# A change to a kernel

A Trainium2 kernel in raw Bass. Each change is traced through the code before it is run; then its result is given, and at the end why.

## The inputs

From the reference program:

~~~python
kernel_name = 'mk_seq_postln_d4_jaxref_r8_10c649'
~~~

The reference program's inputs, by name, type and shape:

~~~text
L0_attn_x: float32 [2, 512, 256]
L0_attn_wq: float32 [256, 256]
L0_attn_wk: float32 [256, 256]
L0_attn_wv: float32 [256, 256]
L0_attn_wu: float32 [256, 256]
L0_attn_wo: float32 [256, 256]
L0_ffn_Wg: float32 [8, 256, 256]
L0_ffn_Wu: float32 [8, 256, 256]
L0_ffn_Wd: float32 [8, 256, 256]
L0_ffn_Ga: float32 [2, 256, 64]
L0_ffn_Gb: float32 [2, 64, 256]
L0_ffn_Ua: float32 [2, 256, 64]
L0_ffn_Ub: float32 [2, 64, 256]
L0_ffn_Da: float32 [2, 256, 64]
L0_ffn_Db: float32 [2, 64, 256]
L0_ffn_Wr: float32 [256, 8]
L0_ffn_temperature: float32 [1]
L1_attn_w_q: float32 [256, 2048]
L1_attn_w_kv: float32 [256, 1024]
L1_attn_w_dense: float32 [2048, 256]
L1_ffn_wg: float32 [32, 256]
L1_ffn_w1: float32 [32, 256, 96]
L1_ffn_v1: float32 [32, 256, 96]
L1_ffn_w2: float32 [32, 96, 256]
L2_attn_W_kvD: float32 [64, 256]
L2_attn_W_qD: float32 [64, 256]
L2_attn_W_kU: float32 [128, 64]
L2_attn_W_vU: float32 [256, 64]
L2_attn_W_qU: float32 [128, 64]
L2_attn_W_rk: float32 [128, 256]
L2_attn_W_rq: float32 [128, 64]
L2_attn_W_o: float32 [256, 256]
L2_ffn_w_up_q: int32 [1024, 256]
L2_ffn_w_up_scale: float32 [1024, 4]
L2_ffn_b_up: float32 [1024]
L2_ffn_w_up_lora_a: float32 [256, 16]
L2_ffn_w_up_lora_b: float32 [16, 1024]
L2_ffn_w_down_q: int32 [256, 1024]
L2_ffn_w_down_scale: float32 [256, 16]
L2_ffn_b_down: float32 [256]
L2_ffn_w_down_lora_a: float32 [1024, 16]
L2_ffn_w_down_lora_b: float32 [16, 256]
L3_attn_Wq: float32 [256, 2048]
L3_attn_Wk: float32 [256, 2048]
L3_attn_Wv: float32 [256, 2048]
L3_attn_Wo: float32 [2048, 256]
L3_attn_lambda_q1: float32 [64]
L3_attn_lambda_k1: float32 [64]
L3_attn_lambda_q2: float32 [64]
L3_attn_lambda_k2: float32 [64]
L3_attn_gn_weight: float32 [2048]
L3_attn_gn_bias: float32 [2048]
L3_ffn_w1: float32 [704, 256]
L3_ffn_w2: float32 [704, 256]
L3_ffn_w3: float32 [256, 704]
~~~

## The kernel

This version passes the check below. Parts that the changes do not touch are left out, as marked.

~~~python
import math
from contextlib import ExitStack
import concourse.bass as bass
from concourse import mybir
P = 128
F32 = mybir.dt.float32
BF16 = mybir.dt.bfloat16
I32 = mybir.dt.int32
F32R = mybir.dt.float32r
ALU = mybir.AluOpType
ACT = mybir.ActivationFunctionType
AX = mybir.AxisListType
D = 256
NT = 8
T = NT * P
DC = D // P
BATCH = 2
SEQ = T // BATCH
HALF = 512
QT = SEQ // P
LN_EPS = 1e-5
def ds(k):
    return bass.ds(k, 1)
class Env:
    pass
class Steps:
    def __init__(self, sem, base=0):
        self.sem, self.base, self.n = sem, base, 0
    def add(self, instruction):
        instruction.then_inc(self.sem, 1)
        self.n += 1
        return self.base + self.n
    def wait(self, eng):
        eng.wait_ge(self.sem, self.base + self.n)
    def do(self, eng, instruction):
        self.add(instruction)
        self.wait(eng)
class Stage:
    def __init__(self, nc, name):
        self.nc, self.name, self.stack = nc, name, ExitStack()
    def __enter__(self):
        self.stack.__enter__()
        return self
    def __exit__(self, *a):
        return self.stack.__exit__(*a)
# ... lines 46 to 52 stand in the diff
        return self.stack.enter_context(self.nc.sbuf_tensor(f"{self.name}_{name}", shape, dt))
    def sem(self, name):
        return self.nc.alloc_semaphore(f"{self.name}_{name}")
def product3(nc, out, stationary, moving, start, stop):
    (s_hi, s_lo), (m_hi, m_lo) = stationary, moving
    nc.tensor.matmul(out, s_hi, m_hi, start=start, stop=False)
    nc.tensor.matmul(out, s_hi, m_lo, start=False, stop=False)
    return nc.tensor.matmul(out, s_lo, m_hi, start=False, stop=stop)
def in_pairs(eng, n, turn):
    for slot in range(2):
        turn(slot, slot, True, n == 2)
    if n > 4:
        with eng.Fori(1, n // 2 - 1) as i:
            for slot in range(2):
                turn(i * 2 + slot, slot, False, False)
    if n > 2:
        for slot in range(2):
            turn(n - 2 + slot, slot, False, True)
def keep_busy(nc, env, bank, n):
    for _ in range(n):
        nc.tensor.matmul(bank, env.identb[:], env.blank[:], start=True, stop=True)
def clear_rows(nc, env):
    for b in range(4):
        last = nc.tensor.matmul(env.bank[4 + b], env.identb[:], env.blank[:], start=True, stop=False)
    return last
class Closing:
    VECTOR_TILES = (6, 7)
    def __init__(self, nc, env, name, st, out, whole, projected, first_bank=0, parts=True, carried=False):
        self.nc, self.env, self.out, self.whole, self.projected = nc, env, out, whole, projected
        self.parts, self.carried = parts, carried
        self.added = None if carried else st.sem("added")
        self.bank = env.bank[first_bank:first_bank + 4]
        self.stats = st.sb("stats", [P, NT, 6])
        self.moments = st.sb("moments", [P, NT, 2])
        self.deviation = st.sb("deviation", [P, NT])
        self.rstd = st.sb("rstd", [P, NT])
# ... lines 89 to 103 left out
    def vector(self, dve):
        nc, env, x_tok = self.nc, self.env, self.env.x_tok
# ... lines 106 to 137 left out
        if self.out is None:
            for half in range(2):
                cols = slice(half * HALF, (half + 1) * HALF)
                if self.whole:
                    dve.wait_ge(self.transposed, 2 * half + 2)
                    nc.vector.tensor_copy(env.x_feat[:, 1, cols], self.bank[2 * half + 1]).then_inc(self.whole_copied, 1)
                for c in range(DC) if self.parts else ():
                    dve.wait_ge(self.high_copied, 2 * half + c + 1)
                    nc.vector.tensor_tensor(env.x_lo[:, c, cols], env.x_feat[:, c, cols] if self.whole else self.bank[2 * half + c],
                                            env.x_hi[:, c, cols].bitcast(F32), ALU.subtract).then_inc(self.low_made, 1)
    def scalar(self, act):
        nc, env, x_tok = self.nc, self.env, self.env.x_tok
# ... lines 150 to 160 left out
        norm(0)
        root(2)
        norm(1)
        norm(2)
        root(3)
        if self.out is None:
            for half in range(2):
                cols = slice(half * HALF, (half + 1) * HALF)
                if self.whole:
                    act.wait_ge(self.transposed, 2 * half + 1)
                    nc.scalar.activation(env.x_feat[:, 0, cols], self.bank[2 * half], ACT.Copy).then_inc(self.feat_copied, 1)
                    act.wait_ge(self.feat_copied, half + 1)
                for c in range(DC) if self.parts else ():
                    if not self.whole:
                        act.wait_ge(self.transposed, 2 * half + c + 1)
                    elif c == 1:
                        act.wait_ge(self.whole_copied, half + 1)
                    nc.scalar.activation(env.x_hi[:, c, cols], env.x_feat[:, c, cols] if self.whole else self.bank[2 * half + c],
                                         ACT.Copy).then_inc(self.high_copied, 1)
    def tensor(self, pe, waiting=True):
        if self.out is None:
            for half in range(2):
                if half and waiting:
                    keep_busy(self.nc, self.env, self.bank[3], 6)
                self.wait_normed(pe, 4 * half + 4)
                for c in range(DC):
                    for i in range(4):
                        last = self.nc.tensor.transpose(self.bank[2 * half + c][:, i * P:(i + 1) * P],
                                                        self.env.x_tok[:, 4 * half + i, c * P:(c + 1) * P], self.env.ident[:])
                    last.then_inc(self.transposed, 1)
            if waiting:
                keep_busy(self.nc, self.env, self.env.bank[7], 8)
    def sync(self, sp):
        if self.out is not None:
            for q in range(NT // 2):
                self.wait_normed(sp, 2 * q + 2)
# ... lines 197 to 203 stand in the diff
        h_hi, h_lo = (st.sb(f"h_{n}", [P, SLOTS, T], F32R) for n in ("hi", "lo"))
        if not exact_w:
            w_hi, w_lo = (st.sb(f"w_{n}", [P, SLOTS, D], F32R) for n in ("hi", "lo"))
        h_high, w_high, h_split, w_split, used = (st.sem(n) for n in ("h_high", "w_high", "h_split", "w_split", "used"))
        projected = st.sem("projected")
# ... lines 209 to 215 stand in the diff
        @block.tensor
        def _(pe):
            def product(k, t):
                tok, slot, stop = slice(t * P, (t + 1) * P), k % SLOTS, t % 2 == 1 and k == nk - 1
                if exact_w:
                    nc.tensor.matmul(close.acc(t), h_hi[:, slot, tok], w[:, k], start=False, stop=False)
                    return nc.tensor.matmul(close.acc(t), h_lo[:, slot, tok], w[:, k], start=False, stop=stop)
                return product3(nc, close.acc(t), (h_hi[:, slot, tok], h_lo[:, slot, tok]), (w_hi[:, slot], w_lo[:, slot]),
# ... lines 224 to 229 stand in the diff
                for t in range(NT):
                    if t % 4 == 0:
                        pe.wait_ge(h_split, 2 * k + t // 4 + 1)
                    mm = product(k, t)
                mm.then_inc(used, 1)
            if not exact_w:
                pe.wait_ge(w_split, nk)
            for t in range(NT):
                for k in range(nk - TAIL, nk):
                    if t % 4 == 0:
                        pe.wait_ge(h_split, 2 * k + t // 4 + 1)
                    mm = product(k, t)
                if t % 2:
                    mm.then_inc(projected, 1)
            close.tensor(pe)
        @block.gpsimd
        def _(pool):
            if not exact_w:
                for k in range(nk):
                    pool.wait_ge(w_high, k + 1)
                    wait_slot(pool, k)
                    nc.gpsimd.tensor_tensor(w_lo[:, k % SLOTS], w[:, k, :], w_hi[:, k % SLOTS].bitcast(F32),
                                            ALU.subtract).then_inc(w_split, 1)
        @block.vector
        def _(dve):
            for k in range(nk):
                wait_slot(dve, k)
                for half in range(2):
                    dve.wait_ge(h_high, 2 * k + half + 1)
                    nc.vector.tensor_tensor(h_lo[:, k % SLOTS, half_cols(half)], hidden[:, k, half_cols(half)],
                                            h_hi[:, k % SLOTS, half_cols(half)].bitcast(F32), ALU.subtract).then_inc(h_split, 1)
            close.vector(dve)
        @block.scalar
        def _(act):
            for k in range(nk):
                wait_slot(act, k)
                if not exact_w:
                    nc.scalar.activation(w_hi[:, k % SLOTS], w[:, k, :], ACT.Copy).then_inc(w_high, 1)
                for half in range(2):
                    nc.scalar.activation(h_hi[:, k % SLOTS, half_cols(half)], hidden[:, k, half_cols(half)], ACT.Copy).then_inc(h_high, 1)
# ... lines 270 to 279 left out
        self.nc, self.env, self.name = nc, env, name
# ... lines 281 to 287 left out
        self.sem = {n: nc.alloc_semaphore(f"{self.name}_{n}") for n in self.SEMS}
# ... lines 289 to 304 left out
        sp.dma_start(t["before"][:], src["const_before"]).then_inc(self.sem["small_loaded"], 16)
# ... lines 306 to 367 left out
class LatentContext(Prefetch):
    H, R, BLOCK = 1024, 16, 64
    HC = H // P
    SHAPES = {"ctx": ([P, DC, T], F32), "wo_t": ([P, DC, D], F32), "up_at": ([R, D], F32), "up_b": ([R, H], F32),
              "down_at": ([R, H], F32), "down_b": ([R, D], F32), "b_up": ([P, HC], F32), "b_down": ([P, D], F32)}
# ... lines 373 to 429 left out
class TernaryPrefetch(Prefetch):
    H = 704
    HC = -(-H // P)
    LAST = H - (HC - 1) * P
    EPS = 1e-8
    SHAPES = {"w1": ([P, DC, H], F32), "w2": ([P, DC, H], F32), "w3": ([P, HC, D], F32),
              "above": ([P, HC, D], F32),
              "row_sum": ([P, 3], F32), "thr": ([P, 2, 3], F32), "ones": ([P, P], F32)}
    SEMS = ("w_loaded0", "w_loaded1", "w_loaded2", "filled", "summed", "total_made", "thr_made", "compared", "quantised")
# ... lines 439 to 444 left out
    def fill(self, pool):
        self.nc.gpsimd.memset(self.t["ones"][:], 1.0).then_inc(self.sem["filled"], 1)
        pool.wait_ge(self.sem["filled"], 1)
        self.nc.gpsimd.memset(self.t["w3"][self.LAST:P, self.HC - 1, :], 0.0).then_inc(self.sem["filled"], 1)
# ... lines 449 to 467 left out
    def quantise(self, pool, i, c, n):
# ... lines 469 to 472 left out
        if n:
            pool.wait_ge(self.sem["quantised"], n)
# ... lines 475 to 480 left out
        nc.gpsimd.tensor_tensor(parts, raw, above, ALU.subtract).then_inc(self.sem["quantised"], 1)
    def load(self, sp):
        H, HC, LAST = self.H, self.HC, self.LAST
# ... lines 484 to 486 left out
        sp.dma_start(t[:, 0:HC - 1, :], w[0:(HC - 1) * P, :].rearrange("(c p) d -> p c d", p=P)).then_inc(self.sem["w_loaded2"], 16)
        sp.dma_start(t[0:LAST, HC - 1, :], w[(HC - 1) * P:H, :]).then_inc(self.sem["w_loaded2"], 16)
def linear_attention(nc, env, pre, nxt):
    bank, x_tok, ident, src = env.bank, env.x_tok, env.ident, env.src
    HEADS, HD = 16, 16
    with Stage(nc, "linatt") as st:
# ... lines 493 to 502 left out
        o_hi, o_lo = (st.sb(f"o_{n}", [P, DC, T], F32R) for n in ("hi", "lo"))
        table = st.sb("table", [P, 1])
        kv = st.sb("kv", [P, BATCH, DC, P])
        norm = st.sb("norm", [P, NT * HEADS])
        rnorm = st.sb("rnorm", [P, NT * HEADS])
        causal_f32 = st.sb("causal_f32", [P, P])
        with ExitStack() as inner:
            sem = lambda n: nc.alloc_semaphore(f"linatt_{n}")
            feat_loaded = [sem(f"feat_loaded{i}") for i in range(2)]
            x_loaded, blanked = sem("x_loaded"), sem("blanked")
            const_loaded = sem("const_loaded")
            const_made = sem("const_made")
            w_loaded = [sem(f"w_loaded{i}") for i in range(3)]
            part_high, part_low = sem("part_high"), sem("part_low")
            q_made = sem("q_made")
            q_read = sem("q_read")
            kv_made = sem("kv_made")
            kv_read = sem("kv_read")
            u_made = sem("u_made")
            u_read = sem("u_read")
            outer_made = sem("outer_made")
            outer_read = sem("outer_read")
            o_made = sem("o_made")
            squared = sem("squared")
            summed = sem("head_summed")
            rooted = sem("head_rooted")
            scaled = sem("scaled")
            gated = sem("gated")
            vec = sem("vec")
            o_transposed = sem("o_transposed")
            o_high, o_low = sem("o_high"), sem("o_low")
            inverted, u_scaled, projected = sem("head_inverted"), sem("u_scaled"), sem("projected")
            acc = lambda t: bank[4 + t // 2][:, t % 2 * D:(t % 2 + 1) * D]
            close = Closing(nc, env, "fin0", st, env.out if env.last == 1 else None, True, projected)
            o_pair = lambda b: bank[b]
            o_of = lambda t: bank[t // 2][:, t % 2 * D:(t % 2 + 1) * D]
            of_heads = lambda a: a.rearrange("p (h e) -> p h e", e=HD)
# ... lines 540 to 546 stand in the diff
                for half in range(2):
                    for c in range(DC):
                        sp.dma_start(env.x_feat[:, c, half_cols(half)], feat[:, c, half_cols(half)]).then_inc(feat_loaded[half], 16)
                sp.dma_start(x_tok[:], src["L0_attn_x"].rearrange("b (t p) d -> p (b t) d", p=P)).then_inc(x_loaded, 16)
                if nxt:
                    nxt.load(sp)
                close.sync(sp)
            @block.gpsimd
            def _(pool):
                nc.gpsimd.memset(env.blank[:], 0.0).then_inc(blanked, 1)
                pool.dma_start(env.ident[:], src["const_ident"]).then_inc(const_loaded, 16)
                pool.dma_start(causal_f32[:], src["const_causal"]).then_inc(const_loaded, 16)
                pool.dma_start(env.head_mask[:], src["const_head_mask"]).then_inc(const_loaded, 16)
                nc.gpsimd.memset(env.eps[:], LN_EPS).then_inc(const_made, 1)
                pool.wait_ge(const_loaded, 48)
                nc.gpsimd.tensor_copy(env.identb[:], env.ident[:]).then_inc(const_made, 1)
                nc.gpsimd.tensor_copy(env.causal[:], causal_f32[:]).then_inc(const_made, 1)
                pool.wait_ge(u_read, NT)
                for half in range(2):
                    pool.wait_ge(inverted, half + 1)
                    for t in range(4 * half + 1, 4 * half + 4):
                        nc.gpsimd.tensor_tensor(of_heads(u_tok[:, t, :]), of_heads(u_tok[:, t, :]), rnorm_of(t), ALU.mult).then_inc(u_scaled, 1)
            jobs = [("x", c, 0) if n == 0 else ("w", c, 0) for c in range(DC) for n in range(2)]
            jobs += [("x", c, 1) for c in range(DC)] + [("w", c, 1) for c in range(DC)] + [("o", 0, 0)]
            W_HALF = 2 * D
            def part(kind, c, i, parts):
                if kind == "x":
                    return (env.x_feat, env.x_hi, env.x_lo)[parts][:, c, half_cols(i)]
                if kind == "w":
                    return (w_in, w_hi, w_lo)[parts][:, c, i * W_HALF:(i + 1) * W_HALF]
                return (wo_in, wo_hi, wo_lo)[parts][:]
            @block.tensor
            def _(pe):
                pe.wait_ge(blanked, 1)
                for _ in range(14):
                    nc.tensor.matmul(bank[7], env.blank[:, 0:P], env.blank[:], start=True, stop=True)
                x_parts = lambda c, cols: (env.x_hi[:, c, cols], env.x_lo[:, c, cols])
# ... lines 584 to 764 left out
    def __init__(self, nc, env, st, name, ch, groups, load_inc, wb_slots, scaled_slots, w_nat=None, w_loaded=None, parts=True):
        self.nc, self.env, self.CH, self.K, self.groups, self.load_inc = nc, env, ch, 2 * ch, groups, load_inc
# ... lines 767 to 920 left out
        nc, env = self.nc, self.env
# ... lines 922 to 970 left out
def golden_experts(nc, env, pre, nxt):
    bank, x_feat, ident, src = env.bank, env.x_feat, env.ident, env.src
    E, F, R, NL = 8, 256, 64, 2
    FC = F // P
# ... lines 975 to 977 left out
    with Stage(nc, "golden") as st:
        w_router, temperature, before, lora_at, lora_b = (pre.t[n] for n in ("w_router", "temperature", "before", "lora_at", "lora_b"))
        small_loaded, lora_loaded = pre.sem["small_loaded"], pre.sem["lora_loaded"]
        inv_temp = st.sb("inv_temp", [P, 1])
        ge = GatedExperts(nc, env, st, "golden", FC, E, 32, 2, 4, pre.t["w_nat"], [pre.sem["w_loaded0"], pre.sem["w_loaded1"]])
# ... lines 983 to 1000 left out
        sem = lambda n: nc.alloc_semaphore(f"golden_{n}")
# ... lines 1002 to 1007 left out
        block = st.block()
# ... lines 1009 to 1118 left out
        def _(dve):
# ... lines 1120 to 1157 left out
            def merge(job):
                i, e = job // NL, job % NL
                whole = down_w[:, e * FC:(e + 1) * FC, :] if i == 2 else low_w[:, e, i]
                dve.wait_ge(lora_made, job + 1)
                dve.wait_ge(*((down_loaded, 16) if i == 2 else (low_loaded, 64)))
                whole = whole.rearrange("p c f -> p (c f)")
                nc.vector.tensor_tensor(whole, whole, bank[LORA_BANK[job]], ALU.add).then_inc(merged, 1)
# ... lines 1165 to 1182 left out
    for b, chunks in CAUSAL_BANKS:
        for kt, at in chunks:
            for qt in range(kt, QT):
                last = nc.tensor.transpose(env.bank[b][:, at + (qt - kt) * P:at + (qt - kt + 1) * P],
                                           probs(qt)[:, kt * P:(kt + 1) * P], env.ident[:])
        last.then_inc(made, 1)
def grouped_attention(nc, env, pre, nxt):
    bank, x_feat, src = env.bank, env.x_feat, env.src
    HEADS, GROUPS, HD = 16, 4, 128
    HPG = HEADS // GROUPS
    UNITS = HPG * BATCH
    JOBS = HPG * 2 + 2 + 2
    SCALE = HD ** -0.5
    with Stage(nc, "gqa") as st:
        w_dense = st.sb("w_dense", [P, HEADS, D])
        ctx = st.sb("ctx", [P, HEADS, T])
        wq_g, wk_g, wv_g = (pre.t[n] for n in ("wq_g", "wk_g", "wv_g"))
        wq_hi, wq_lo, wk_hi, wk_lo = (pre.t[n] for n in ("wq_hi", "wq_lo", "wk_hi", "wk_lo"))
        w_loaded, w_split = pre.sem["w_loaded"], pre.sem["w_split"]
        with Stage(nc, "gqa_att") as at:
            q_hi, q_lo = (at.sb(f"q_{n}", [P, HPG, T], F32R) for n in ("hi", "lo"))
            k_hi, k_lo = (at.sb(f"k_{n}", [P, T], F32R) for n in ("hi", "lo"))
            v_hi, v_lo = (at.sb(f"v_{n}", [P, NT, HD], F32R) for n in ("hi", "lo"))
            PACKED = QT * (QT + 1) // 2 * P
            probs = at.sb("probs", [P, 2, PACKED])
            pt_hi, pt_lo = (at.sb(f"pt_{n}", [P, PACKED], F32R) for n in ("hi", "lo"))
            row = lambda s, qt: probs[:, s, qt * (qt + 1) // 2 * P:(qt + 1) * (qt + 2) // 2 * P]
            turned = [slice(0, 4 * P), slice(4 * P, 7 * P), slice(7 * P, 10 * P)]
            turned_bank = [bank[4], bank[5][:, 0:3 * P], bank[7][:, 0:3 * P]]
            neg_max = at.sb("neg_max", [P, 2, QT])
            row_sum = at.sb("row_sum", [P, 2, QT])
            inv_sum = at.sb("inv_sum", [P, 2, QT])
            sem = lambda n: nc.alloc_semaphore(f"gqa_{n}")
            dense_loaded = sem("dense_loaded")
            proj_made, proj_high, proj_low = sem("proj_made"), sem("proj_high"), sem("proj_low")
            scores_made, maxed, exped = sem("scores_made"), sem("maxed"), sem("exped")
# ... lines 1219 to 1225 stand in the diff
            job_bank = lambda j: bank[j] if j < EARLY else bank[(4, 5, 7)[j % 3]]
            @block.sync
            def _(sp):
                sp.dma_start(w_dense[:], src["L1_attn_w_dense"].rearrange("(h p) n -> p h n", p=P)).then_inc(dense_loaded, 16)
                with sp.Fori(0, GROUPS - 1) as i:
                    sp.wait_ge(proj_made, i * JOBS + JOBS)
                    pre.load(sp, i + 1)
                sp.wait_ge(dense_loaded, 16)
            @block.gpsimd
            def _(pool):
                def normalise(g, u):
                    s = u % 2
                    pool.wait_ge(inverted, g * UNITS + (u + 1))
                    for qt in range(QT):
                        tile = row(s, qt)
                        last = nc.gpsimd.tensor_tensor(tile, tile, inv_sum[:, s, qt:qt + 1].to_broadcast([P, (qt + 1) * P]), ALU.mult)
                    last.then_inc(probs_ready, 1)
                with pool.Fori(0, GROUPS - 1) as g:
                    for u in range(UNITS):
                        if 2 <= u < 6:
                            pre.split_part(pool, g + 1, u - 2)
                        normalise(g, u)
                for u in range(UNITS):
                    normalise(GROUPS - 1, u)
            @block.tensor
            def _(pe):
                def project(g, j):
                    kind, h, half = jobs[j]
                    cols = slice(half * HALF, (half + 1) * HALF)
                    out = job_bank(j)
                    if j >= 6:
                        pe.wait_ge(proj_low, g * JOBS + (j - 2))
                    if kind == "v":
                        for i in range(4):
                            t = half * 4 + i
                            for c in range(DC):
# ... lines 1262 to 1434 left out
        finish_layer(nc, env, "fin2", HEADS, ctx, w_dense, out=env.out if env.last == 3 else None, nxt=nxt)
def top8_experts(nc, env, pre, nxt):
# ... lines 1437 to 1441 left out
    with Stage(nc, "top8") as work:
        if True:
            w_router, small_loaded = pre.t["w_router"], pre.sem["small_loaded"]
# ... lines 1445 to 1450 left out
            ge = GatedExperts(nc, env, work, "top8", CH, GROUPS, 64, CH, 2 * CH, pre.t["w_nat"],
                              [pre.sem["w_loaded0"], pre.sem["w_loaded1"]], parts=False)
# ... lines 1453 to 1463 left out
            def _(sp):
# ... lines 1465 to 1478 left out
                for g in range(GROUPS - 1):
                    if g + 2 < GROUPS:
                        sp.wait_ge(ge.w_split, (g + 1) * CH)
                        pre.load_group(sp, g + 2, g % 2)
# ... lines 1483 to 1555 left out
def latent_attention(nc, env, pre, nxt):
# ... lines 1557 to 1565 left out
    HIGH, LOW = 0, 1
    K_PARTS, Q_PARTS = (HIGH, LOW, HIGH, LOW), (HIGH, LOW, LOW, HIGH)
    STAGED = 16 * len(K_PARTS) * 2
    WIDE = 2 * TILE
    packed = [0, SEQ, SEQ + 3 * P, SEQ + 5 * P]
    PACKED = SEQ + 6 * P
    W = lambda n: src[f"L2_attn_W_{n}"]
    with Stage(nc, "mla") as st:
        ctx = nxt.t["ctx"]
        with Stage(nc, "mla_att") as at:
            w_t, cos, sin = (pre.t[n] for n in ("w_t", "cos", "sin"))
            w_loaded, table_loaded = pre.sem["w_loaded"], pre.sem["table_loaded"]
            latent = at.sb("latent", [P, T])
            latent_scale = at.sb("latent_scale", [P, 1])
            table = at.sb("table", [P, 1])
            parts = at.sb("parts", [P, 2, 2, 2, T], F32R)
            k_feat = at.sb("k_feat", [P, 2, T], F32R)
            q_own = at.sb("q_own", [P, 2, PAIR, T], F32R)
            v_pad = at.sb("v_pad", [P, NT, HEADS, WIDE])
            inv = at.sb("inv", [P, 2, SEQ])
            probs = at.sb("probs", [P, 2, QT, SEQ])
            by_cos, by_sin, turned = probs[:, 0, 0:2, :], probs[:, 0, 2:4, :], probs[:, 1, 0:2, :]
            probs_t = at.sb("probs_t", [P, PUNITS, PACKED])
            neg_max = at.sb("neg_max", [P, 2, QT])
            zeroed = at.sem("zeroed")
            v_filled = at.sem("v_filled")
            scale_made = at.sem("scale_made")
            latent_made, latent_read = at.sem("latent_made"), at.sem("latent_read")
            rope_made, nope_made = at.sem("rope_made"), at.sem("nope_made")
            by_tables, added, rope_high, nope_high = (at.sem(n) for n in ("by_tables", "added", "rope_high", "nope_high"))
            rope_low, nope_low = at.sem("rope_low"), at.sem("nope_low")
            v_made, v_read = at.sem("v_made"), at.sem("v_read")
            first_staged, staged = at.sem("first_staged"), [at.sem("staged0"), at.sem("staged1")]
            first_q_staged = [at.sem("first_q_staged0"), at.sem("first_q_staged1")]
            q_staged = [at.sem("q_staged0"), at.sem("q_staged1")]
            second_q_staged = at.sem("second_q_staged")
# ... lines 1602 to 1608 stand in the diff
            ORDER, WITH = (0, 2, 1, 3), (2, 2, 3, 4)
            context_bank = lambda p: bank[6 if p % 2 else 3]
            PIECES = ((0, (0, 3)), (0, (1, 2)), (1, (0, 3)), (1, (1, 2)))
            LAG = 3
            half_cols = lambda half: slice(half * HALF, (half + 1) * HALF)
            def stage_k(eng, p, cols, made, kinds=(0, 1)):
                for kind in kinds:
                    for part in range(4):
                        to, at_row = part * 32 + kind * 16, p * 16
                        eng.dma_start(k_feat[to:to + 16, p % 2, cols].bitcast(F32),
                                      parts[at_row:at_row + 16, 0, kind, K_PARTS[part], cols].bitcast(F32)).then_inc(made, 16)
            def stage_q(eng, p, j, cols, made, kinds=(0, 1)):
                for kind in kinds:
                    for part in range(4):
                        to, at_row = part * 32 + kind * 16 + 8 * j, p * 16 + 8 * j
                        eng.dma_start(q_own[to:to + 8, p % 2, j, cols].bitcast(F32),
                                      parts[at_row:at_row + 8, 1, kind, Q_PARTS[part], cols].bitcast(F32)).then_inc(made, 16)
            @block.sync
            def _(sp):
                nxt.load(sp)
                for half in range(2):
                    for kind, low in enumerate((nope_low, rope_low)):
                        sp.wait_ge(low, 2 * half + 1)
                        stage_k(sp, 0, half_cols(half), first_staged if half == 0 else staged[0], (kind,))
                stage_k(sp, 1, slice(0, T), staged[1])
                for p in range(2, PAIRS):
                    sp.wait_ge(scores_made, (p - 1) * PUNITS * QT)
                    stage_k(sp, p, slice(0, T), staged[p % 2])
            @block.tensor
            def _(pe):
                pe.wait_ge(w_loaded, 16)
                for half in range(2):
                    for c in range(DC):
                        last = nc.tensor.matmul(bank[4 + half], w_t[:, 0, c, :], x_feat[:, c, half_cols(half)], start=c == 0, stop=c == 1)
                    last.then_inc(latent_made, 1)
                for half in range(2):
# ... lines 1645 to 1860 left out
def four_bit_ffn(nc, env, pre, nxt):
    bank, x_tok, src = env.bank, env.x_tok, env.src
    H, BLOCK, HC = pre.H, pre.BLOCK, pre.HC
    W = lambda n: src[f"L2_ffn_{n}"]
    ctx, wo_t, down_at, down_b, b_up, b_down = (pre.t[n] for n in ("ctx", "wo_t", "down_at", "down_b", "b_up", "b_down"))
    with Stage(nc, "q4") as st:
        down_t = st.sb("down_t", [P, HC, D])
        hidden = st.sb("hidden", [P, HC, T])
        with Stage(nc, "q4_up") as up:
# ... lines 1870 to 1873 left out
            down_q = up.sb("down_q", [P, HC, D])
            down_scale = up.sb("down_scale", [P, HC, D])
# ... lines 1876 to 1918 left out
            def _(pe):
# ... lines 1920 to 1930 left out
                for hc in range(HC):
# ... lines 1932 to 1953 left out
            def _(act):
                act.wait_ge(pre.sem["wo_loaded"], 16)
# ... lines 1956 to 1962 left out
                for j, (hc, half) in enumerate(jobs):
                    act.wait_ge(hidden_made, j + 1)
                    nc.scalar.activation(hidden[:, hc, half * HALF:(half + 1) * HALF], bank[4 + j % 4], ACT.Relu,
                                         bias=b_up[:, hc:hc + 1]).then_inc(hidden_read, 1)
            @block.vector
            def _(dve):
# ... lines 1969 to 1971 left out
                up_deq = pre.up_parts()[0]
                dve.wait_ge(pre.sem["up_scaled"], 4)
                for j in range(4):
                    dve.wait_ge(pre.sem["up_lora_made"], j + 1)
# ... lines 1976 to 1982 left out
        finish_layer(nc, env, "fin5", HC, hidden, down_t, out=env.out if env.last == 6 else None, whole=False)
def differential_attention(nc, env, pre, nxt):
# ... lines 1985 to 1991 left out
    with Stage(nc, "diff") as st:
# ... lines 1993 to 2024 left out
            for t in range(ACT_TILES[0]):
                n = h * NT + t
                last = nc.vector.tensor_scalar(ctx_tok[:, t, h, :], ctx_tok[:, t, h, :], mean[:, n:n + 1], var[:, n:n + 1],
                                               ALU.subtract, ALU.mult)
            last.then_inc(normed, 1)
        def normalise_by_scalar(h):
            nc.scalar.wait_ge(vec[h // EARLY_HEADS], 9)
            for t in ACT_TILES:
                n = h * NT + t
                last = nc.scalar.activation(ctx_tok[:, t, h, :], ctx_tok[:, t, h, :], ACT.Identity,
                                            scale=var[:, n:n + 1], bias=spread[:, n:n + 1])
            last.then_inc(normed_act, 1)
        with Stage(nc, "diff_att") as at:
            lam_in = [ctx_tok[:, NT - 1, HEADS - 2 + i // 2, (i % 2) * DH:(i % 2 + 1) * DH] for i in range(4)]
            lam_prod = ctx_tok[:, NT - 1, HEADS - 3].rearrange("p (i d) -> p i d", d=DH)
            lam_dot = at.sb("lam_dot", [P, 2])
            neg_lam = at.sb("neg_lam", [P, 1])
            w, w_hi, w_lo = (pre.t[n] for n in ("w", "w_hi", "w_lo"))
            w_split = pre.sem["w_split"]
            wv_hi, wv_lo = (at.sb(f"wv_{n}", [P, DC, 2 * HD], F32R) for n in ("hi", "lo"))
            raw_v = lambda c: w[:, :, 2, c, :]
            q_hi, q_lo, k_hi, k_lo = (at.sb(n, [P, T], F32R) for n in ("q_hi", "q_lo", "k_hi", "k_lo"))
            v_tok = env.x_feat[:].rearrange("p h (t e) -> p h t e", e=HD)
            probs = at.sb("probs", [P, QT, 2, SEQ])
            mixed = at.sb("mixed", [P, 2, QT, SEQ])
            mixed_t = at.sb("mixed_t", [P, 2, QT, SEQ])
            neg_max = at.sb("neg_max", [P, QT, 2])
            row_sum = at.sb("row_sum", [P, QT, 2])
            inv_sum = at.sb("inv_sum", [P, TURN, QT, 2])
            ratio = at.sb("ratio", [P, QT])
            sem = at.sem
            lam_loaded, lam_steps, lam_exped = sem("lam_loaded"), sem("lam_steps"), sem("lam_exped")
            k_made, v_made, q_made, v_read = sem("k_made"), sem("v_made"), sem("q_made"), sem("v_read")
            v_rounded, v_split = sem("v_rounded"), sem("v_split")
            k_high_made, k_low_made = sem("k_high_made"), sem("k_low_made")
            q_high_made, q_low_made = sem("q_high_made"), sem("q_low_made")
            scores_made, maxed, exped = sem("scores_made"), sem("maxed"), sem("exped")
# ... lines 2062 to 2068 stand in the diff
            v_bank = lambda job: bank[4 + job] if isinstance(job, int) and job < 2 else bank[7]
            @block.sync
            def _(sp):
                for i, n in enumerate(("q1", "k1", "q2", "k2")):
                    sp.dma_start(lam_in[i], src[f"L3_attn_lambda_{n}"].partition_broadcast(P)).then_inc(lam_loaded, 16)
                sp.dma_start(gn_raw[:], src["L3_attn_gn"]).then_inc(gn_loaded, 16)
                sp.dma_start(wo[:], src["L3_attn_Wo"].rearrange("(h p) n -> p h n", p=P)).then_inc(gn_loaded, 16)
                with sp.Fori(0, PAIRS - 1) as i:
                    for slot in range(2):
                        sp.wait_ge(q_made, i * TURN + (slot + 3))
                        sp.wait_ge(v_split, i * DC + DC)
                        pre.load_head(sp, i * 2 + (slot + 2), slot)
                sp.wait_ge(gn_loaded, 32)
            @block.gpsimd
            def _(pool):
                def split_v(pair):
                    both = lambda a, c: a[:, c].rearrange("p (h e) -> p h e", h=2)
                    for c in range(DC):
                        nc.gpsimd.tensor_tensor(both(wv_hi, c), raw_v(c), pre.t["zeros"][:].to_broadcast([P, 2, HD]),
                                                ALU.add).then_inc(v_rounded, 1)
                    for c in range(DC):
                        pool.wait_ge(v_rounded, pair * DC + (c + 1))
                        nc.gpsimd.tensor_tensor(both(wv_lo, c), raw_v(c), both(wv_hi, c).bitcast(F32), ALU.subtract).then_inc(v_split, 1)
                split_v(0)
                with pool.Fori(0, PAIRS - 1) as i:
                    for slot in range(2):
                        pool.wait_ge(q_made, i * TURN + (slot + 3))
                        pre.split_head(pool, i * 2 + (slot + 2), slot, i * 48 + 96)
                    pool.wait_ge(v_made, i * TURN + TURN)
                    pool.wait_ge(mixed_made, i * TURN + (TURN - 1))
                    split_v(i + 1)
            @block.tensor
            def _(pe):
                def project_kq(unit, u, j, out):
                    slot, b = u % 2, u // 2 % 2
                    cols = slice(b * HALF, (b + 1) * HALF)
                    for c in range(DC):
# ... lines 2106 to 2493 left out
                    nc.scalar.activation(w_hi[:, h], wo[:, h], ACT.Copy, scale=gn[:, 0, h:h + 1]).then_inc(w_high, 1)
                weights(0)
                weights(1)
                for h in range(HEADS):
                    if h == 5:
                        root(1)
                    if h == HEADS - 1:
                        act.wait_ge(shift_summed, HEADS)
                        nc.scalar.activation(shift_hi[:], shift_row[:, 1], ACT.Copy).then_inc(shift_high, 1)
                    if h >= 2:
                        act.wait_ge(used, h - 1)
                    for half in range(2):
                        n = 2 * h + half
                        act.wait_ge(feat_made, n + 1)
                        nc.scalar.activation(h_hi[:, h % 2, half * HALF:(half + 1) * HALF], bank[n % 4], ACT.Copy).then_inc(h_high, 1)
                    if h + 2 < HEADS:
                        normalise_by_scalar(h + 2)
                        weights(h + 2)
                    if nxt and 1 <= h < TOTAL_AT:
                        nxt.sum_up(act, h - 1)
                close.scalar(act)
            @block.sync
            def _(sp):
                if nxt:
                    nxt.load(sp)
                close.sync(sp)
            no.close_block()
def ternary_ffn(nc, env, pre, nxt):
    bank = env.bank
    H, HC, LAST = pre.H, pre.HC, pre.LAST
    rows = lambda c: P if c < HC - 1 else LAST
    with Stage(nc, "tern") as st:
        w_in_t, w3_t = (pre.t["w1_t"], pre.t["w2_t"]), pre.t["w3_t"]
        gate = st.sb("gate", [P, 2, HALF])
        hidden = st.sb("hidden", [P, HC, T])
        table = st.sb("table", [P, 1])
# ... lines 2530 to 2536 stand in the diff
                    pre.quantise(pool, 2, c, 2 * DC + c)
            @block.vector
            def _(dve):
                nc.vector.memset(hidden[LAST:P, HC - 1, :], 0.0)
                for j in range(2 * HC):
                    hc, half, s = j // 2, j % 2, j % 2
                    r = rows(hc)
                    dve.wait_ge(gated, j + 1)
                    dve.wait_ge(x2_made, j + 1)
                    nc.vector.tensor_tensor(hidden[0:r, hc, half * HALF:(half + 1) * HALF], gate[0:r, s, :],
                                            bank[4 + 2 * s + 1][0:r, :], ALU.mult).then_inc(multiplied, 1)
            @block.tensor
            def _(pe):
                pe.wait_ge(pre.sem["quantised"], 2 * DC)
                for j in range(2 * HC):
                    hc, half, s = j // 2, j % 2, j % 2
                    r = rows(hc)
                    if j >= 2:
                        pe.wait_ge(multiplied, j - 1)
                    for i, made in ((0, x1_made), (1, x2_made)):
                        for c in range(DC):
                            for n, part in enumerate((env.x_hi, env.x_lo)):
                                last = nc.tensor.matmul(bank[4 + 2 * s + i][0:r, :], w_in_t[i][:, c, hc * P:hc * P + r],
                                                        part[:, c, half * HALF:(half + 1) * HALF], start=c + n == 0, stop=c + n == 2)
                        last.then_inc(made, 1)
            @block.scalar
            def _(act):
                nc.scalar.activation(table[:], env.eps[:], ACT.Sigmoid)
                for j in range(2 * HC):
                    hc, s = j // 2, j % 2
                    r = rows(hc)
                    act.wait_ge(x1_made, j + 1)
# ... lines 2569 to 2575 stand in the diff
    env.src, env.out, env.last = src, out.rearrange("b s d -> (b s) d"), last
    with ExitStack() as keep:
        sb = lambda n, shape, dt=F32: keep.enter_context(nc.sbuf_tensor(n, shape, dt))
        env.x_tok = sb("x_tok", [P, NT, D])
        env.x_feat = sb("x_feat", [P, DC, T])
        start = nc.sbuf_base
        env.x_hi = sb("x_hi", [P, DC, T], F32R)
        env.x_lo = sb("x_lo", [P, DC, T], F32R)
        behind, nc.sbuf_base = nc.sbuf_base, start
        env.x_raw = nc.alloc_sbuf_tensor("x_raw", [P, 2, DC, T], F32)
        assert nc.sbuf_base == behind
        env.ident = sb("ident", [P, P])
        env.head_mask = sb("head_mask", [P, P])
        env.identb = sb("identb", [P, P], BF16)
        env.causal = sb("causal", [P, P], BF16)
        env.eps = sb("eps", [P, 1])
        env.blank = sb("blank", [P, HALF], BF16)
        env.psum = keep.enter_context(nc.psum_tensor("psum", [P, 8, 512], F32))
        env.bank = [env.psum[:, i, :] for i in range(8)]
        top = nc.sbuf_top
        sizes = [p.size() if p else 0 for p in PREFETCH] + [0]
        ahead = [p(nc, env, f"ahead{i}") if p else None for i, p in enumerate(PREFETCH)] + [None]
        for i, layer in enumerate(LAYERS[:last]):
            nxt = ahead[i + 1] if i + 1 < last else None
            if nxt:
                if i + 1 == len(LAYERS) - 1 or (i + 1) % 2 == 0:
                    nxt.place(top)
                else:
                    nxt.place(top - max(sizes[i], sizes[i + 2]))
            alive = [p.low for p in (ahead[i], nxt) if p and (p is not nxt or i + 1 not in LATE)]
            nc.sbuf_top = min(alive + [top])
            with nc.cleanup_on_exit():
                layer(nc, env, ahead[i], nxt)
LAYERS = [linear_attention, golden_experts, grouped_attention, top8_experts, latent_attention, four_bit_ffn, differential_attention,
          ternary_ffn]
PREFETCH = [None, GoldenPrefetch, GroupedPrefetch, TopPrefetch, LatentPrefetch, LatentContext, DifferentialPrefetch, TernaryPrefetch]
LATE = {3, 7}
LAST = 8
# ... lines 2614 to 2629 left out
def layouts(inputs):
# ... lines 2631 to 2638 left out
    a["L0_ffn_lora_at"] = twice(np.stack([a.pop(f"L0_ffn_{n}a").transpose(2, 0, 1) for n in "GUD"], axis=1))
    a["L0_ffn_lora_b"] = twice(np.stack([a.pop(f"L0_ffn_{n}b").transpose(1, 0, 2) for n in "GUD"], axis=1))
# ... lines 2641 to 2654 left out
    a["L3_attn_gn"] = np.stack([a.pop(f"L3_attn_gn_{n}").reshape(-1, P).T for n in ("weight", "bias")], axis=1)
# ... lines 2656 to 2672 left out
~~~

## The check

Each version is built for the chip and then run in the instruction-level simulator with its race detector on. The run must end, and the outputs must be finite and agree with the reference within bounds. A version can fail by a data race, a semaphore race, a deadlock, NaN or inf, wrong values, a read of memory that it has not written, or a refusal by the build. The simulator fills memory that was never written with NaN and refuses most reads of bytes that still belong to an earlier tile.

## Change 1, to the kernel above

~~~diff
--- before.py
+++ after.py
@@ -46,7 +46,7 @@
     def block(self):
         self.blocks = ExitStack()
         self.stack.push(self.blocks)
-        return self.blocks.enter_context(self.nc.Block())
+        return self.blocks.enter_context(self.nc.Block(no_gpsimd_drain=True))
     def close_block(self):
         self.blocks.close()
     def sb(self, name, shape, dt=F32):
@@ -197,7 +197,7 @@
                 sp.dma_start(self.out[2 * q * P:(2 * q + 2) * P, :].rearrange("(t p) d -> p t d", p=P),
                              self.env.x_tok[:, 2 * q:2 * q + 2, :]).then_inc(self.stored, 16)
             sp.wait_ge(self.stored, 16 * (NT // 2))
-def finish_layer(nc, env, name, nk, hidden, w, out=None, exact_w=False, whole=True, nxt=None):
+def finish_layer(nc, env, name, nk, hidden, w, out=None, exact_w=False, whole=True, nxt=None, w_made=None):
     bank = env.bank
     SLOTS = min(nk, 4)
     with Stage(nc, name) as st:
@@ -209,7 +209,7 @@
         close = Closing(nc, env, name, st, out, whole, projected)
         TAIL = min(nk, 3)
         half_cols = lambda half: slice(half * HALF, (half + 1) * HALF)
-        block = st.stack.enter_context(nc.Block())
+        block = st.stack.enter_context(nc.Block(no_gpsimd_drain=True))
         def wait_slot(eng, k):
             if k >= SLOTS:
                 eng.wait_ge(used, k - SLOTS + 1)
@@ -224,6 +224,8 @@
                                 start=False, stop=stop)
             keep_busy(nc, env, bank[0], 5)
             clear_rows(nc, env)
+            if w_made:
+                pe.wait_ge(*w_made)
             for k in range(nk - TAIL):
                 if not exact_w:
                     pe.wait_ge(w_split, k + 1)
@@ -540,7 +542,7 @@
             rnorm_of = lambda t: rnorm[:, t * HEADS:(t + 1) * HEADS].unsqueeze(2).to_broadcast([P, HEADS, HD])
             half_norm = lambda half: slice(half * QT * HEADS, (half + 1) * QT * HEADS)
             half_cols = lambda half: slice(half * HALF, (half + 1) * HALF)
-            block = inner.enter_context(nc.Block())
+            block = inner.enter_context(nc.Block(no_gpsimd_drain=True))
             @block.sync
             def _(sp):
                 feat = src["L0_attn_x_feat"].rearrange("(c p) t -> p c t", p=P)
@@ -1219,7 +1221,7 @@
             inverted, probs_ready = sem("inverted"), sem("probs_ready")
             t_made, t_high_act, t_high_dve, t_low = sem("t_made"), sem("t_high_act"), sem("t_high_dve"), sem("t_low")
             ctx_made, ctx_read = sem("ctx_made"), sem("ctx_read")
-            block = at.stack.enter_context(nc.Block())
+            block = at.stack.enter_context(nc.Block(no_gpsimd_drain=True))
             jobs = [("k", 0, 0), ("q", 0, 0), ("k", 0, 1), ("v", 0, 0), ("q", 0, 1), ("v", 0, 1)]
             jobs += [("q", h, half) for h in range(1, HPG) for half in range(2)]
             EARLY = 3
@@ -1602,7 +1604,7 @@
             scores_made, maxed, exped = at.sem("scores_made"), at.sem("maxed"), at.sem("exped")
             t_made, t_read_act, t_read_dve = at.sem("t_made"), at.sem("t_read_act"), at.sem("t_read_dve")
             ctx_made, ctx_read, inverted = at.sem("ctx_made"), at.sem("ctx_read"), at.sem("inverted")
-            block = at.stack.enter_context(nc.Block())
+            block = at.stack.enter_context(nc.Block(no_gpsimd_drain=True))
             place = lambda n: (n // PUNITS, n % PUNITS % 2, n % PUNITS // 2) if n >= PUNITS else (0, n // 2, n % 2)
             probs_slot = lambda b, j: 2 * j + b
             score = (bank[0][:, 0:P], bank[1][:, 0:2 * P], bank[0][:, P:SEQ], bank[2])
@@ -2062,7 +2064,7 @@
             inverted, ratioed, mixed_made = sem("inverted"), sem("ratioed"), sem("mixed_made")
             t_made, t_read = sem("t_made"), sem("t_read")
             ctx_made, ctx_read, stats_made = sem("ctx_made"), sem("ctx_read"), sem("stats_made")
-            block = at.stack.enter_context(nc.Block())
+            block = at.stack.enter_context(nc.Block(no_gpsimd_drain=True))
             rows = [slice(0, DH), slice(DH, P)]
             k_bank = lambda unit: bank[4 + 2 * unit] if isinstance(unit, int) and unit < 2 else bank[7]
             q_bank = lambda unit: bank[5 + 2 * unit] if isinstance(unit, int) and unit < 2 else bank[7]
@@ -2530,7 +2532,7 @@
         with ExitStack() as inner:
             sem = lambda n: inner.enter_context(nc.semaphore(f"tern_{n}"))
             x1_made, x2_made, gated, multiplied = sem("x1_made"), sem("x2_made"), sem("gated"), sem("multiplied")
-            block = inner.enter_context(nc.Block())
+            block = inner.enter_context(nc.Block(no_gpsimd_drain=True))
             @block.gpsimd
             def _(pool):
                 for c in range(HC):
@@ -2569,7 +2571,8 @@
                     if j >= 2:
                         act.wait_ge(multiplied, j - 1)
                     nc.scalar.activation(gate[0:r, s, :], bank[4 + 2 * s][0:r, :], ACT.Sigmoid, scale=-1.0).then_inc(gated, 1)
-        finish_layer(nc, env, "fin7", HC, hidden, w3_t, out=env.out if env.last == 8 else None, exact_w=True)
+        finish_layer(nc, env, "fin7", HC, hidden, w3_t, out=env.out if env.last == 8 else None, exact_w=True,
+                     w_made=(pre.sem["quantised"], 2 * DC + HC))
 def program(nc, src, out, last=8):
     env = Env()
     env.golden = (1.0 / math.e, 0.5 - math.log(4.0 / 3.0), 0.5)
~~~

### Trace

1. The hunks in order.
   - `Stage.block`: `nc.Block()` becomes `nc.Block(no_gpsimd_drain=True)`; this reaches every block made through a Stage's `block()` (golden, top8, q4, differential closing).
   - `finish_layer` gains the parameter `w_made=None`.
   - `finish_layer`'s own block gets the flag.
   - `finish_layer`'s tensor body: after `clear_rows`, `if w_made: pe.wait_ge(*w_made)`.
   - The blocks in linear attention, gqa_att, mla_att, diff_att and tern get the flag.
   - The `fin7` call passes `w_made=(pre.sem["quantised"], 2 * DC + HC)`.
   No buffer, bank, tag or shape changes.

2. What the flag removes. Its name says that the block's end no longer drains the gpsimd engine. The Trainium skill says a drain waits for the engine to go fully idle, and that a sequencer only waits for earlier instructions to be dispatched. So after the change a Pool instruction, or a write of its, may still be in flight when the next block's engines begin. Whether the other engines still meet at the block's end is not printed; the flag's name covers gpsimd only. The question for each block is therefore: is each Pool write, and each Pool read, followed by a wait in some engine that stays drained, or by a wait in the next block?

3. The tern block. Pool runs `pre.quantise(pool, 2, c, 2 * DC + c)` for c in 0..HC-1. H = 704, so HC = 6 and LAST = 704 - 640 = 64. Each call ends with `nc.gpsimd.tensor_tensor(parts, raw, above, ALU.subtract).then_inc(self.sem["quantised"], 1)`. Calls with n = 4..9 wait `quantised >= n` before part of their work, so the last call waits for 9 and its own final subtract makes 10. Nothing inside tern waits for 10: the tensor body waits only `pe.wait_ge(pre.sem["quantised"], 2 * DC)` = 4. The w3 writes are then read in fin7 as `w[:, k]`, so the removed drain was what ordered the last one.

4. Does the new wait cover it? `2 * DC + HC` = 4 + 6 = 10, exactly the total: 2*DC = 4 subtracts for w1 and w2 (i in 0,1; c in 0,1, n = 0..3) and 6 for w3. The n argument counts previous increments, consistent with n = 4..9 for w3. The count is reachable, and only the full total meets it. One increment per quantise is printed; other increments of `quantised` would contradict `if n: pool.wait_ge(self.sem["quantised"], n)`.

5. Is the wait before the first read? In fin7 `exact_w=True`, so neither `w_hi` nor `w_lo` exists, and the Pool body is empty. The only readers of `w` are the tensor products `nc.tensor.matmul(close.acc(t), h_hi[:, slot, tok], w[:, k], ...)`. The wait stands after `clear_rows` and before the k loop. nk = 6, TAIL = 3, so k = 0..2 in the first loop and 3..5 in the second; all come after it on the same tensor queue. `keep_busy` and `clear_rows` touch `identb` and `blank` only. The w3 read closes.

6. Does the semaphore survive into fin7? `quantised` is `nc.alloc_semaphore(f"{self.name}_{n}")` in the prefetch object, not the `inner` ExitStack. The tern semaphores x1_made and the rest are released when `inner` closes, and none is incremented by Pool or waited on by Pool in the printed part. In the Pool loop only `pre.quantise` appears, on `pre.sem` semaphores. `thr_made` and such are also prefetch-owned. No semaphore race there.

7. Memory reuse after tern. fin7 allocates h_hi, h_lo and stats after `hidden` in SBUF while the w3 tiles live in the prefetch region. Pool's late work writes `parts`, the subtract's output, and reads `raw` and `above`, all in pre.t (`above` [P, HC, D] is in SHAPES). `nc.sbuf_top = min(alive + [top])` keeps the prefetch region out of fin7's allocation, as `ahead[7]` is alive in layer 7. Nothing else is overwritten.

8. linear attention. Pool's last work is the u_scaled multiplies: 3 per half, six increments, on `u_tok`. Their results feed the rest of the layer's o projection; the consumers lie in the omitted lines, but with `u_scaled` counted they wait through PE/DVE within the same block before the closing. The early memsets and copies (`blanked`, `const_made`) carry increments. `env.eps`, `env.identb` and `env.causal` are read in later layers as well: `const_made` totals 3. Pool executes these before `pool.wait_ge(u_read, NT)`, and per-core order plus the later `u_scaled` completion put them well behind. The waiters on `const_made` are in omitted lines. The DMA loads of ident, causal and head_mask are waited by `pool.wait_ge(const_loaded, 48)`.

9. Is `env.causal` ordered for later layers? It is written by the third const increment; a wait for 3 is not printed. If only Pool-queue order stood, the six multiplies' waiters would still follow it in queue order; engine completion on one queue is FIFO for GpSimd as the Trainium skill describes the queue, though each core runs ahead separately.

10. finish_layer with inexact w. Pool writes `w_lo` and increments `w_split` nk times. The tensor body has `pe.wait_ge(w_split, nk)` before the tail products, so the last Pool write completes before PE's last matmuls, hence before `projected` and the closing norms. Pool reads of `w` and `w_hi` finish with the same increment. Closed inside the block.

11. gqa_att. Pool's `normalise` increments `probs_ready` once per unit, on the last of four multiplies only (QT = 4). The total is GROUPS*UNITS = 32. The transposes of `probs` must wait on it for every unit, since their results make ctx. Could the first three tiles' writes be unfinished at that increment? Pool instructions with the same partition layout: each core does its share in order, and the increment needs all eight cores done with the last, each having done the earlier ones first. That arrangement is unchanged. `pre.split_part` runs only for g+1 up to GROUPS-1, and its results are read by the projections of that group. Closed as far as shown.

12. diff_att. Pool ends with `split_v(i + 1)` at i = PAIRS-2; `v_split` reaches PAIRS*DC, and the v projections of the last pair read `wv_hi` and `wv_lo`, so PE must wait for them. `pre.split_head` feeds the k/q projections of the last heads. Both are consumed inside the block.

13. mla_att and the Stage blocks (golden, top8, q4_up, differential closing). Their Pool bodies are omitted. The hazard is a Pool write consumed only in the next block, such as q4's `down_t` or golden's merged weights; fin5 reads `down_t` with `w_high` activations on ACT, and has no `w_made`. Who writes `down_t` is left out; the scalar body waits `wo_loaded` and the vector body handles the merges, so its writer is likely ACT or DVE. Those engines' ends are not affected by the flag.

14. Pool DMA at a block end. Pool-issued DMAs printed are the three constant loads, and they are waited. Prefetch loads run on sync in the printed lines. Pool's prefetch fills for the next layer (`fill`: `ones`, the w3 memset) carry `filled` increments, and the only printed wait on `filled` orders the second memset after the first. The w3 memset covers rows 64..127 of chunk 5, read by Pool's own quantise and by the sums; lines left out.

15. Weighing. The one Pool result in print that crossed a block boundary unwaited is w3_t, and the change adds precisely its wait with an exact count of 10 ahead of every reader. The riskiest access is fin7's `w[:, k]` read, closed by `pe.wait_ge(*w_made)`. The remaining risk is an unprinted Pool output crossing a boundary. The forecast is a pass.

Verdict before the run: it passes the check (chance of passing: 80 in 100).

### Result

The version passed the check.

## Why change 1 passed

A near version failed with a data race:

~~~text
RaceCondition: Single-core race (core 0)
READ(ahead7_w3_t) without proper synchronization with prior op WRITE(ahead7_w3_t) which is Pool instruction #611, but this READ is only synchronized with Pool instructions through #610.
Prior Instruction I-14840 :  PL TensorTensor wait:S[ahead7_compared]>=20 out=[dt.float32r@ahead7_w3_t_set+1280:[[1536, 128], [1, 256]]] in=[dt.float32@ahead7_w3_set+1280:[[1536, 128], [1, 256]], dt.float32@ahead7_above_set:[[1536, 128], [1, 256]]] op=AluOpType.subtract  update:S[ahead7_quantised]++1
[cut]
~~~

From that version to this one:

~~~diff
--- before.py
+++ after.py
@@ -198,5 +198,5 @@
                              self.env.x_tok[:, 2 * q:2 * q + 2, :]).then_inc(self.stored, 16)
             sp.wait_ge(self.stored, 16 * (NT // 2))
-def finish_layer(nc, env, name, nk, hidden, w, out=None, exact_w=False, whole=True, nxt=None):
+def finish_layer(nc, env, name, nk, hidden, w, out=None, exact_w=False, whole=True, nxt=None, w_made=None):
     bank = env.bank
     SLOTS = min(nk, 4)
@@ -225,4 +225,6 @@
             keep_busy(nc, env, bank[0], 5)
             clear_rows(nc, env)
+            if w_made:
+                pe.wait_ge(*w_made)
             for k in range(nk - TAIL):
                 if not exact_w:
@@ -2570,5 +2572,6 @@
                         act.wait_ge(multiplied, j - 1)
                     nc.scalar.activation(gate[0:r, s, :], bank[4 + 2 * s][0:r, :], ACT.Sigmoid, scale=-1.0).then_inc(gated, 1)
-        finish_layer(nc, env, "fin7", HC, hidden, w3_t, out=env.out if env.last == 8 else None, exact_w=True)
+        finish_layer(nc, env, "fin7", HC, hidden, w3_t, out=env.out if env.last == 8 else None, exact_w=True,
+                     w_made=(pre.sem["quantised"], 2 * DC + HC))
 def program(nc, src, out, last=8):
     env = Env()
~~~

It could most easily have broken at fin7's read of `w[:, k]`. With `no_gpsimd_drain=True`, the end of tern's block no longer guarantees that Pool has finished. Pool's last ternary call subtracts into w3_t and increments `quantised`. Inside tern, the tensor engine's only wait on `quantised` is `pe.wait_ge(pre.sem["quantised"], 2 * DC)`, which is 4.

The line that holds is `pe.wait_ge(*w_made)` with `(pre.sem["quantised"], 2 * DC + HC)`: 4 + 6 = 10. It stands before both product loops on the tensor queue, and with `exact_w=True` no other engine reads `w`.

The near version already has the flag and lacks only this wait. Its message names the write as Pool #611, a subtract into `ahead7_w3_t_set+1280` that updates `ahead7_quantised`. Rows are 1536 = 6 × 256 elements, so 1280 = 5 × 256 is chunk 5, the last. The read is covered only through #610. The message as printed does not name the reader; likely it is a fin7 matmul.

The deciding rule comes from the message: the read must be synchronized with the write itself. The Trainium skill agrees that cross-engine dependencies need a semaphore. In the starting kernel the block ended without the flag, so its Pool drain likely protected this read.

The trace in hindsight. Steps 3 to 5 decided it: the total of 10 and the wait's place before every product are right.

Step 5 is loose: `keep_busy` and `clear_rows` "touch `identb` and `blank` only". Those are the operands read; they also write PSUM, bank[0] and banks 4 to 7. No read of w3_t follows from that.

Step 13 gives golden's merged weights as an example of a Pool write. The printed `merge` writes them with `nc.vector.tensor_tensor`, so the flag does not concern that write. The step also names only ACT as a reader of `down_t` in fin5; without `exact_w`, Pool reads `w[:, k, :]` there too.

Steps 8, 9, 11, 12, 13 and 14 rested on left-out lines or guesses, notably the waiters on `const_made`, the writer of `down_t` and the Pool bodies of the Stage blocks. The pass shows the checker found no race at those places; it does not show which lines order them, nor anything about a chip. No second fault was named.

To carry over. When a change drops the Pool drain at a block's end, list each Pool write read in a later block and check that the reader is synchronized with Pool instructions through that write, as here by a wait on the write's own semaphore for the full count, including the last increment.
